# A change to a kernel

A Trainium2 kernel in raw Bass. Each change is traced through the code before it is run; then its result is given, and at the end why.

## The inputs

From the reference program:

~~~python
kernel_name = 'mk_decoder_postln_d1_seqx_r4_33bc7c'
~~~

The reference program's inputs, by name, type and shape:

~~~text
x: float32 [16, 256, 256]
ctx_2048: float32 [16, 77, 512]
L0_attn_Wqkv: float32 [256, 768]
L0_attn_Wproj: float32 [256, 256]
L0_attn_bproj: float32 [256]
L0_xattn_w_qkv: float32 [768, 256]
L0_xattn_w_proj: float32 [256, 256]
L0_xattn_b_proj: float32 [256]
L0_ffn_router_w: float32 [8, 256]
L0_ffn_router_b: float32 [8]
L0_ffn_gate_w: float32 [8, 1024, 256]
L0_ffn_up_w: float32 [8, 1024, 256]
L0_ffn_down_w: float32 [8, 256, 1024]
~~~

## The kernel

This version passes the check below. Parts that the changes do not touch are left out, as marked.

~~~python
import concourse.bass as bass
from concourse import mybir
from contextlib import ExitStack
B, N, C, H, D = 16, 256, 256, 16, 16
NCTX = 77
BAND = 8
P = 128
TT = N // P
KT = C // P
WIN = P + BAND
W0 = [0, N - WIN]
NK = N + NCTX
EPS = 1e-5
SCALE = float(D) ** -0.5
NE, F = 8, 1024
FM = F // P
TM = 256
# ... lines 18 to 23 left out
SPARE = NE * CAP
NSLOT = SPARE + TM
LEVELS = (B * N + TM - 1) // TM
NTOK = B * N // P
# ... lines 28 to 35 stand in the diff
HALVES = 2
SIZES = [P, P, TT * WIN, NE, NE * LEVELS, NE * NE, NTILE * NE, NE, B * TT, TMT]
IDENT, UPPER, MASK, EXPERT, LEVEL, LOWER, TILE, REGION, TOKEN, NOWHERE, NCONST = [sum(SIZES[:i]) for i in range(11)]
CX = C + 4
AT_TOKEN, AT_EXPERT, AT_GATE, AT_MORE = range(C, CX)
class Step:
    def __init__(self, s, par, half, low, high):
        self.s, self.par, self.half, self.low, self.high = s, par, half, low, high
    def since(self, n):
        return self.low >= n
    def before(self, n):
        return self.high < n
def steps(eng, body, total=B, front=4, back=2, chain=None, per_pair=0, lanes=2):
    for s in range(front):
        body(Step(s, s % lanes, s // lanes, s, s))
    turns = (total - front - back) // lanes
    start = chain.at if chain else 0
    with eng.Fori(0, turns) as i:
        if chain:
            chain.at, chain.inside = i * per_pair + start, 0
        for par in range(lanes):
            body(Step(i * lanes + (front + par), par, i + front // lanes, front + par, total - back - lanes + par))
        if chain:
            assert chain.inside == per_pair, chain.inside
    if chain:
        chain.at, chain.inside = start + turns * per_pair, None
    for s in range(total - back, total):
        body(Step(s, s % lanes, s // lanes, s, s))
def alone(eng):
    eng.nop(nofuse=True)
class Chain:
    def __init__(self, eng, sem):
        self.eng, self.sem, self.at, self.inside = eng, sem, 0, None
    def mark(self, ins):
        self.at = self.at + 1
# ... lines 71 to 73 left out
    def wait(self, apart=False):
        self.eng.wait_ge(self.sem, self.at)
        if apart:
            alone(self.eng)
# ... lines 78 to 87 stand in the diff
        def sb(name, shape, dt=fp32):
            return ctx.enter_context(nc.sbuf_tensor(name, shape, dt))
        def sem(name):
            return ctx.enter_context(nc.semaphore(name))
# ... lines 92 to 109 stand in the diff
        block = ctx.enter_context(nc.Block())
        @block.sync
        def _(sp):
            sp.dma_start(w[:], hbm["wqkv"].rearrange("(k p) n -> p k n", p=P)).then_inc(weights_loaded, 16)
            def load(st):
                if st.since(2):
                    sp.wait_ge(v_filled, st.s - 1)
                    sp.wait_ge(low_ready, st.s * 3 - 3)
# ... lines 118 to 122 left out
                             ).then_inc(x_loaded[st.par], 16)
                if st.since(2):
# ... lines 125 to 130 stand in the diff
            def store(st):
                for b, name in ((0, "q1"), (1, "k1")):
# ... lines 133 to 147 stand in the diff
            for par in range(2):
                sp.wait_ge(stored[par], 64 * B // 2)
            sp.wait_ge(kept_loaded, 16 * kept["loads"])
        @block.tensor
        def _(pe):
            pe.wait_ge(weights_loaded, 16)
# ... lines 154 to 160 stand in the diff
                        for k in range(KT):
                            last = nc.tensor.matmul(ps[st.par][b][:, m * N:(m + 1) * N],
# ... lines 163 to 173 left out
        def _(act):
# ... lines 175 to 180 left out
            act.dma_start(kept["const"][:], hbm["const"]).then_inc(kept_loaded, 16)
# ... lines 182 to 223 stand in the diff
            nc.vector.tensor_copy(kept["identb"][:], const[:, IDENT:IDENT + P])
            nc.vector.tensor_copy(kept["trib"][:], const[:, UPPER:UPPER + P])
            nc.vector.tensor_copy(kept["maskb"][:].rearrange("p t n -> p (t n)"), const[:, MASK:MASK + TT * WIN])
            for i in range(2 * TT):
                nc.vector.tensor_copy(kept["iota4"][:, i], const[:, EXPERT:EXPERT + NE])
# ... lines 229 to 261 stand in the diff
    x_out = hbm["x2" if cross else "x1"]
    wide = TT * N if cross else TT * WIN
    tiles = H * TT if cross else H
    chunks = 3 if cross else 2
    ahead = AHEAD if cross else 0
    ctx = ExitStack()
    with ctx:
        def sb(name, shape, dt=fp32):
            return ctx.enter_context(nc.sbuf_tensor(u + name, shape, dt))
        def sem(name):
            return ctx.enter_context(nc.semaphore(u + name))
        def bank(name):
            return ctx.enter_context(nc.psum_tensor(u + name, [P, 512], fp32))
        qs, ks, va = kept["qs"], kept["ks"], kept["va"]
        resid = kept["resid"]
# ... lines 277 to 285 stand in the diff
        on = sb("on", [P, PAIRS, N])
# ... lines 287 to 296 left out
        const, identb, maskb, eps = kept["const"], kept["identb"], kept["maskb"], kept["eps"]
        ident = const[:, IDENT:IDENT + P]
        if cross:
# ... lines 300 to 322 left out
            rowf = sb("rowf", [1, NTILE])
# ... lines 324 to 332 stand in the diff
        sm_bank = [bank(f"sm{i}") for i in range(sms)]
        pv_bank = bank("pv")
        m0 = bank("m0")
# ... lines 336 to 342 stand in the diff
        sm_filled, sm_drained = sem("sm_filled"), sem("sm_drained")
        st_filled, st_drained = sem("st_filled"), sem("st_drained")
        tl_filled, tl_drained = sem("tl_filled"), sem("tl_drained")
        pv_filled, pv_drained, on_ready = sem("pv_filled"), sem("pv_drained"), sem("on_ready")
        nmp_ready, nm_filled, nm_drained = sem("nmp_ready"), sem("nm_filled"), sem("nm_drained")
# ... lines 348 to 359 left out
            zeros_set, tail_ready, padded = sem("zeros_set"), sem("tail_ready"), sem("padded")
# ... lines 361 to 367 stand in the diff
            if st.since(1):
                body(Step(st.s - 1, 1 - st.par, st.half - (1 - st.par), st.low - 1, st.high - 1), *args)
        def following_maximum(body, st, n):
            if n < tiles - ahead and st.before(B - 1):
                body(Step(st.s + 1, 1 - st.par, st.half + st.par, st.low + 1, st.high + 1), ahead + n)
            if tiles - ahead <= n < tiles and st.before(B - 2):
                body(Step(st.s + 2, st.par, st.half + 1, st.low + 2, st.high + 2), n - (tiles - ahead))
        @block.sync
# ... lines 376 to 384 stand in the diff
                    load_qk(sp, hbm, kept, cross, 1, 1, half)
                load_rest(sp, hbm, kept, cross, 1, 1)
            load_maxima(Step(0, 0, 0, 0, 0))
            def store_x(st):
                sp.wait_ge(xn_ready, st.s + 1)
# ... lines 390 to 404 stand in the diff
                sp.dma_start(hbm["sum"][B * N:].rearrange("(t p) n -> p t n", p=P), zeros[:, :, 0:C]).then_inc(padded, 16)
                sp.dma_start(hbm["xs"][SPARE:].rearrange("(t p) n -> p t n", p=P), zeros[:]).then_inc(padded, 16)
                sp.wait_ge(tail_ready, 1)
                for e in range(NE):
                    row = sp.value_load(kept["tail_of"][0:1, e:e + 1], min_val=0, max_val=SPARE - TM)
# ... lines 410 to 412 left out
            def step(st):
                more, behind = st.before(B - 2), not st.before(B - 2) and not cross
                for half in range(HALVES):
                    if more or behind:
                        if cross:
                            sp.wait_ge(tl_filled, st.s * (H // 2) + (half + 1) * (H // 2 // HALVES))
                        else:
                            sp.wait_ge(st_filled, st.s * H + (half + 1) * (H // HALVES))
# ... lines 421 to 450 left out
            else:
                store_projected(last)
                sp.wait_ge(p_stored, 48 * B)
            for par in range(2):
# ... lines 455 to 506 stand in the diff
                    if g == 0:
                        pe.wait_ge(rest_loaded[st.par], (st.half + 1) * (3 if cross else 2) * 16)
                    pe.wait_ge(st_drained, st.s * H + (g + 1) * HU)
                    if cross:
                        pe.wait_ge(tl_drained, st.s * (H // 2) + (g + 1) * (HU // 2))
                    if st.since(1) or g >= 1:
# ... lines 513 to 519 stand in the diff
                        cols, rhs = slice(0, N), pm[:, g % 2, j, c * N:(c + 1) * N]
# ... lines 521 to 526 left out
            def turn_maxima(st):
                pe.wait_ge(nmp_ready, st.s + 1)
                if st.since(1):
                    pe.wait_ge(nm_drained, st.s)
# ... lines 531 to 540 stand in the diff
                    if t == 0:
                        pe.wait_ge(resid_ready, st.s + 1)
                        if cross:
                            pe.wait_ge(nm_drained, st.s + 2 if st.before(B - 1) else B)
                        if st.since(1):
                            pe.wait_ge(rk_drained if cross else v_drained, st.s)
# ... lines 547 to 553 left out
            def turn_x(st):
                pe.wait_ge(xn_ready, st.s + 1)
                if st.since(1) and not cross:
                    pe.wait_ge(res_ready, st.s * 2)
# ... lines 558 to 603 left out
            def step(st):
                nxt = Step(st.s + 1, 1 - st.par, st.half + st.par, st.low + 1, st.high + 1)
                n = 0
                def then(piece, *args):
                    piece(*args)
                    more_maxima()
# ... lines 610 to 614 left out
                def more_maxima():
                    nonlocal n
                    following_maximum(maximum, st, n)
                    n += 1
# ... lines 619 to 628 stand in the diff
                                tail(project, st, t, a)
# ... lines 630 to 668 left out
        def _(act):
            chain = Chain(act, act_seq)
            nc.scalar.preload_act_table_set("natural_log_exp_and_others")
            def probabilities(st, pair):
# ... lines 673 to 675 left out
                for e in range(2):
                    h = pair * 2 + e
                    act.wait_ge(st_filled, st.s * H + (h + 1))
                    nc.scalar.activation(pm[:, g % 2, h % HU], st_bank[e][:, 0:wide], ACT.Exp,
# ... lines 680 to 692 stand in the diff
                    act.wait_ge(lg_filled if cross else v_filled, st.s)
                nc.scalar.copy(xnT[:].rearrange("p k t -> p (k t)"), m1[:]).then_inc(tr_drained, 1)
            def high_q(st):
# ... lines 696 to 711 stand in the diff
            def spread(st):
                act.wait_ge(stats_ready, st.s + 1)
                chain.link(nc.scalar.activation(lnv[:, st.par], mv[:, st.par, :, 1], ACT.Ln, bias=eps[:]))
                nc.scalar.activation(rstd[:, st.par], lnv[:, st.par], ACT.Exp, scale=-0.5).then_inc(rstd_ready, 1)
            def norm(st):
                act.wait_ge(shift_ready, st.s + 1)
                if st.since(2):
                    act.wait_ge(x_stored[st.par], st.half * 16)
                    if cross:
                        act.wait_ge(scattered[st.par], st.half * 64)
# ... lines 722 to 726 left out
            def step(st):
                for pair in range(H // 2):
# ... lines 729 to 741 left out
                    if pair == 7 and not cross:
                        tail(drain_v, st)
                if cross and st.before(B - 1):
                    drain_maxima(Step(st.s + 1, 1 - st.par, st.half + st.par, st.low + 1, st.high + 1))
# ... lines 746 to 755 left out
                drain_v(last)
# ... lines 757 to 770 stand in the diff
                        "p (t n) -> p t n", t=TT), AX.X, negate=True).then_inc(sm_drained, 1)
# ... lines 772 to 779 left out
            def divide(st, g):
                chain.wait()
                at = g % 2 * D
                chain.mark(nc.vector.tensor_tensor(blocks(joined[:])[:, :, at:at + D],
                                                   blocks(turned[:, g % 2])[:, :, 0:D], rden[:, g % 2].to_broadcast([P, N // 32, D]), ALU.mult))
            def turn_back(st, g):
                chain.wait(apart=True)
# ... lines 787 to 801 left out
            def refine(st, n):
# ... lines 803 to 816 left out
                else:
                    nc.vector.scalar_tensor_tensor(shift[:, st.par], mean, -1.0, t1, ALU.mult, ALU.mult
# ... lines 819 to 828 stand in the diff
                residue(st, 1, m1)
            def choose(st, n):
# ... lines 831 to 840 left out
                elif n == 2:
                    chain.wait(apart=True)
# ... lines 843 to 939 left out
            def step(st):
# ... lines 941 to 992 left out
        def _(pool):
            chain = Chain(pool, pool_seq)
            def split_maxima(st):
                pool.wait_ge(sm_drained, st.s * tiles + tiles)
# ... lines 997 to 1018 stand in the diff
                chain.link(nc.gpsimd.tensor_copy(xn[:, st.par, :, AT_TOKEN].bitcast(u32),
                                                 const[:, bass.ds(st.s * TT + TOKEN, TT)]))
# ... lines 1021 to 1029 left out
            def add_bias(st):
                pool.wait_ge(rest_loaded[st.par], (st.half + 1) * (3 if cross else 2) * 16)
                alone(pool)
                nc.gpsimd.tensor_tensor(resid[:, st.par], resid[:, st.par], bias[:], ALU.add).then_inc(resid_ready, 1)
            split_maxima(Step(0, 0, 0, 0, 0))
            def step(st):
# ... lines 1036 to 1050 stand in the diff
    ctx = ExitStack()
    with ctx:
        def sb(name, shape, dt=fp32):
            return ctx.enter_context(nc.sbuf_tensor("e_" + name, shape, dt))
        def sem(name):
            return ctx.enter_context(nc.semaphore("e_" + name))
        def bank(name):
            return ctx.enter_context(nc.psum_tensor("e_" + name, [P, 512], fp32))
# ... lines 1059 to 1094 left out
        def _(sp):
            sp.dma_start(xs[:, 0], slots("xs", 0)).then_inc(xs_loaded[0], 16)
            def load(st):
# ... lines 1098 to 1109 left out
                row = sp.value_load(row_of[0:1, bass.ds(st.s, 1)], min_val=0, max_val=NSLOT - TM)
# ... lines 1111 to 1275 left out
def finish(nc, hbm):
    fp32 = mybir.dt.float32
    ALU, ACT = mybir.AluOpType, mybir.ActivationFunctionType
    ctx = ExitStack()
    with ctx:
        def sb(name, shape, dt=fp32):
            return ctx.enter_context(nc.sbuf_tensor("o_" + name, shape, dt))
        def sem(name):
            return ctx.enter_context(nc.semaphore("o_" + name))
# ... lines 1285 to 1294 left out
        loaded = [sem(f"loaded{i}") for i in range(ROUNDS)]
        stats_ready, rstd_ready, shift_ready = sem("stats_ready"), sem("rstd_ready"), sem("shift_ready")
        out_ready, stored = sem("out_ready"), sem("stored")
# ... lines 1298 to 1301 left out
        def rows(name, i):
# ... lines 1303 to 1357 left out
def program(nc, hbm):
# ... lines 1359 to 1370 stand in the diff
    hbm["x2"] = hbm["sum"][0:B * N].rearrange("(b n) c -> b n c", b=B)
    with ExitStack() as ctx:
        routed = {name: ctx.enter_context(nc.sbuf_tensor(name + "s", [P, n], fp32))
                  for name, n in (("count", NE), ("const", NCONST))}
        routed.update(
            gu_raw=ctx.enter_context(nc.sbuf_tensor("gu_raw", [P, 2, 2, KT, F], fp32)),
            wd_raw=ctx.enter_context(nc.sbuf_tensor("wd_raw", [P, FM, C], fp32)),
            gu_loaded=[ctx.enter_context(nc.semaphore(f"gu_loaded{i}")) for i in range(2)],
            wd_loaded=ctx.enter_context(nc.semaphore("wd_loaded")))
        for name, shape, dt in (("zeros", [P, TMT, CX], fp32), ("expf", [P, NTILE], fp32),
                                ("expert_of", [1, NTILE], i32), ("row_of", [1, NTILE], i32), ("tail_of", [1, NE], i32)):
            routed[name] = ctx.enter_context(nc.sbuf_tensor(name, shape, dt))
        first = ctx.enter_context(ExitStack())
# ... lines 1384 to 1392 stand in the diff
            "wx": keep("wx", [P, KT, 3 * C]),
            "identb": keep("identb", [P, P], bf16),
# ... lines 1395 to 1400 left out
        for which in "12":
            kept["qk_loaded" + which] = [[ctx.enter_context(nc.semaphore(f"qk{which}_loaded{a}{b}"))
                                          for b in range(HALVES)] for a in range(2)]
            kept["rest_loaded" + which] = [ctx.enter_context(nc.semaphore(f"rest{which}_loaded{a}")) for a in range(2)]
        project_first(nc, hbm, kept)
        attention(nc, hbm, kept, cross=False)
        attention(nc, hbm, kept, cross=True)
# ... lines 1408 to 1410 left out
def constants():
# ... lines 1412 to 1416 left out
    for t in range(TT):
        apart = np.abs(t * P + p - (W0[t] + np.arange(WIN)))
# ... lines 1419 to 1428 left out
def kernel(x, ctx_2048, L0_attn_Wqkv, L0_attn_Wproj, L0_attn_bproj, L0_xattn_w_qkv, L0_xattn_w_proj,
# ... lines 1430 to 1435 left out
    def heads_last(a, axis):
        shape = a.shape
# ... lines 1438 to 1444 stand in the diff
        a = np.asarray(a).reshape(NE, F, KT, P)
        return np.ascontiguousarray(a.transpose(0, 3, 2, 1).reshape(NE, P, KT * F))
    def down(a):
        a = np.asarray(a).reshape(NE, C, FM, P)
# ... lines 1449 to 1455 stand in the diff
        "bp2": np.asarray(L0_xattn_b_proj).reshape(1, C),
        "rw": lay(L0_ffn_router_w, 1, 0), "rb": np.asarray(L0_ffn_router_b).reshape(1, NE),
# ... lines 1458 to 1461 left out
    hbm = {n: nc.dram_tensor("in_" + n, a.shape, mybir.dt.from_np(a.dtype), kind="ExternalInput").ap()
           for n, a in arrays.items()}
# ... lines 1464 to 1467 left out
~~~

## The check

Each version is built for the chip and then run in the instruction-level simulator with its race detector on. The run must end, and the outputs must be finite and agree with the reference within bounds. A version can fail by a data race, a semaphore race, a deadlock, NaN or inf, wrong values, a read of memory that it has not written, or a refusal by the build. The simulator fills memory that was never written with NaN and refuses most reads of bytes that still belong to an earlier tile. The race detector takes semaphore waits and drains, with what follows from them, as order. Queue order serves between TensorE's matmuls and transposes, except in the row-tile case below; on another engine it does not order a compute instruction's write after an earlier compute instruction's read, whatever the distance. It also counts as data races, when nothing orders them, two engines on one PSUM bank and 32-partition quadrant, reads included; two matmuls from different row tiles of one tiling mode into one bank and quadrant; and two Pool instructions in which different Q7 cores both read or both write the same 16 partitions, the cores being counted from each operand's start partition. A wait on an engine's compute instruction covers its earlier compute instructions. Most reads of SBUF or PSUM bytes last written under another tensor's name are refused, padding included.

## Change 1, to the kernel above

~~~diff
--- before.py
+++ after.py
@@ -28,8 +28,10 @@
 UNITS, HU = 4, 4
 PAIRS = UNITS // 2
 MASKED = -1e30
-PLANES = {"q": [(0, 3), (0, 2), (0, 1)], "k": [(0, 3), (1, 3), (2, 3)]}
-ROWS = 6 * D
+PLANES = {"q": [(0, 2), (0, 1)], "k": [(0, 1), (0, 2)]}
+ROWS = 3 * D
+LOADS = 8
+NKP = N + P
 AHEAD = 8
 GROUP = 4
 ROUNDS = NTOK // GROUP
@@ -78,10 +80,10 @@
     def link(self, ins, apart=False):
         self.mark(ins)
         self.wait(apart)
-def kept_at(b, plane):
-    return 2 - plane if b else plane
+def row_group(h):
+    return 64 * (h % 2), h // 2
 def project_first(nc, hbm, kept):
-    fp32, bf16 = mybir.dt.float32, mybir.dt.bfloat16
+    fp32, fp32r = mybir.dt.float32, mybir.dt.float32r
     ALU = mybir.AluOpType
     ctx = ExitStack()
     with ctx:
@@ -92,18 +94,16 @@
         w = sb("a_w", [P, KT, 3 * C])
         xT = sb("a_xT", [P, 2, KT, N])
         cT = sb("a_cT", [P, 2, KT * NCTX])
-        res = sb("a_res", [P, 2, 2, KT * N])
-        planes = sb("a_planes", [P, 2, 2, 3, KT * N], bf16)
-        cres = sb("a_cres", [P, 2, KT * NCTX])
-        cplanes = sb("a_cplanes", [P, 2, 3, KT * NCTX], bf16)
-        vo = sb("a_vo", [P, 2, TT, H, 2 * D])
+        planes = sb("a_planes", [P, 2, 2, 2, KT * N], fp32r)
+        cplanes = sb("a_cplanes", [P, 2, 2, KT * NCTX], fp32r)
+        vo = sb("a_vo", [P, 2, TT, C])
         ps = [[ctx.enter_context(nc.psum_tensor(f"a_ps{a}{b}", [P, 512], fp32)) for b in range(3)]
               for a in range(2)]
         weights_loaded, kept_loaded = sem("a_weights_loaded"), sem("a_kept_loaded")
         x_loaded = [sem(f"a_x_loaded{i}") for i in range(2)]
-        ones_set = sem("a_ones_set")
+        ks_set = sem("a_ks_set")
         q_filled, k_filled, v_filled = sem("a_q_filled"), sem("a_k_filled"), sem("a_v_filled")
-        high_ready, res_ready, mid_ready = sem("a_high_ready"), sem("a_res_ready"), sem("a_mid_ready")
+        high_ready = sem("a_high_ready")
         v_ready, low_ready = sem("a_v_ready"), sem("a_low_ready")
         stored = [sem(f"a_stored{i}") for i in range(2)]
         pool_seq = sem("a_pool_seq")
@@ -125,6 +125,8 @@
                     store(Step(st.s - 2, st.par, st.half - 1, st.low - 2, st.high - 2))
                 if st.low == st.high == 3:
                     sp.wait_ge(stored[0], 64)
+                    sp.wait_ge(ks_set, 1)
+                    alone(sp)
                     load_qk(sp, hbm, kept, False, 0, 0, 0)
                 if st.low == st.high == B - 2:
                     load_qk(sp, hbm, kept, False, 0, 0, 1)
@@ -133,15 +135,15 @@
                     sp.wait_ge(low_ready, st.s * 3 + (b + 2))
                     alone(sp)
                     sp.dma_start(hbm[name][bass.ds(st.s, 1)].rearrange("a l (m p) t -> p (a l) m t", p=P),
-                                 planes[:, st.par, b].rearrange("p l (m t) -> p l m t", m=KT)
+                                 planes[:, st.par, b].bitcast(fp32).rearrange("p l (m t) -> p l m t", m=KT)
                                  ).then_inc(stored[st.par], 16)
                 sp.dma_start(hbm["k2"][bass.ds(st.s, 1), :, :, N:].rearrange("a l (m p) t -> p (a l) m t", p=P),
-                             cplanes[:, st.par].rearrange("p l (m t) -> p l m t", m=KT)
+                             cplanes[:, st.par].bitcast(fp32).rearrange("p l (m t) -> p l m t", m=KT)
                              ).then_inc(stored[st.par], 16)
                 sp.wait_ge(v_ready, st.s + 1)
                 alone(sp)
                 sp.dma_start(hbm["v1"][bass.ds(st.s, 1)].rearrange("a (t p) n -> p (a t) n", p=P),
-                             vo[:, st.par].rearrange("p t h d -> p t (h d)")).then_inc(stored[st.par], 16)
+                             vo[:, st.par]).then_inc(stored[st.par], 16)
             steps(sp, load)
             for s in range(B - 2, B):
                 store(Step(s, s % 2, s // 2, s, s))
@@ -154,7 +156,7 @@
             def project(st):
                 pe.wait_ge(x_loaded[st.par], st.half * 32 + 32)
                 if st.since(2):
-                    pe.wait_ge(res_ready, st.s * 3 - 3)
+                    pe.wait_ge(low_ready, st.s * 3 - 3)
                     pe.wait_ge(v_ready, st.s - 1)
                 for b, filled in ((0, q_filled), (1, k_filled)):
                     for m in range(KT):
@@ -182,42 +184,27 @@
             act.dma_start(kept["rw"][:], hbm["rw"].rearrange("(k p) e -> p k e", p=P)).then_inc(kept_loaded, 16)
             for t in range(TT):
                 act.dma_start(kept["rb"][:, t], hbm["rb"].to_broadcast([P, NE])).then_inc(kept_loaded, 16)
-            act.wait_ge(ones_set, 1)
             def split(st):
                 if st.since(2):
                     act.wait_ge(stored[st.par], st.half * 64)
                 act.wait_ge(x_loaded[st.par], st.half * 32 + 32)
-                nc.scalar.copy(cplanes[:, st.par, kept_at(1, 0)], cT[:, st.par]).then_inc(high_ready, 1)
+                nc.scalar.copy(cplanes[:, st.par, 0], cT[:, st.par]).then_inc(high_ready, 1)
                 for b, filled in ((0, q_filled), (1, k_filled)):
                     act.wait_ge(filled, st.s + 1)
-                    nc.scalar.copy(planes[:, st.par, b, kept_at(b, 0)], ps[st.par][b][:]).then_inc(high_ready, 1)
-                act.wait_ge(res_ready, st.s * 3 + 1)
-                nc.scalar.copy(cplanes[:, st.par, kept_at(1, 1)], cres[:, st.par]).then_inc(mid_ready, 1)
-                for b in range(2):
-                    act.wait_ge(res_ready, st.s * 3 + (b + 2))
-                    nc.scalar.copy(planes[:, st.par, b, kept_at(b, 1)], res[:, st.par, b]).then_inc(mid_ready, 1)
+                    nc.scalar.copy(planes[:, st.par, b, 0], ps[st.par][b][:]).then_inc(high_ready, 1)
                 act.wait_ge(v_filled, st.s + 1)
-                nc.scalar.copy(vo[:, st.par, :, :, 0:D],
-                               ps[st.par][2][:].rearrange("p (t h d) -> p t h d", t=TT, h=H)).then_inc(v_ready, 1)
+                nc.scalar.copy(vo[:, st.par].rearrange("p t n -> p (t n)"), ps[st.par][2][:]).then_inc(v_ready, 1)
             steps(act, split)
         @block.vector
         def _(dve):
-            nc.vector.memset(vo[:, :, :, :, D:], 1.0).then_inc(ones_set, 1)
             def split(st):
                 dve.wait_ge(high_ready, st.s * 3 + 1)
-                nc.vector.tensor_tensor(cres[:, st.par], cT[:, st.par], cplanes[:, st.par, kept_at(1, 0)],
-                                        ALU.subtract).then_inc(res_ready, 1)
+                nc.vector.tensor_tensor(cplanes[:, st.par, 1], cT[:, st.par], cplanes[:, st.par, 0], ALU.subtract
+                                        ).then_inc(low_ready, 1)
                 for b in range(2):
                     dve.wait_ge(high_ready, st.s * 3 + (b + 2))
-                    nc.vector.tensor_tensor(res[:, st.par, b], ps[st.par][b][:],
-                                            planes[:, st.par, b, kept_at(b, 0)], ALU.subtract).then_inc(res_ready, 1)
-                dve.wait_ge(mid_ready, st.s * 3 + 1)
-                nc.vector.tensor_tensor(cplanes[:, st.par, kept_at(1, 2)], cres[:, st.par],
-                                        cplanes[:, st.par, kept_at(1, 1)], ALU.subtract).then_inc(low_ready, 1)
-                for b in range(2):
-                    dve.wait_ge(mid_ready, st.s * 3 + (b + 2))
-                    nc.vector.tensor_tensor(planes[:, st.par, b, kept_at(b, 2)], res[:, st.par, b],
-                                            planes[:, st.par, b, kept_at(b, 1)], ALU.subtract).then_inc(low_ready, 1)
+                    nc.vector.tensor_tensor(planes[:, st.par, b, 1], ps[st.par][b][:], planes[:, st.par, b, 0],
+                                            ALU.subtract).then_inc(low_ready, 1)
             steps(dve, split)
             dve.wait_ge(kept_loaded, 16 * kept["loads"])
             const = kept["const"]
@@ -229,33 +216,40 @@
         @block.gpsimd
         def _(pool):
             chain = Chain(pool, pool_seq)
-            chain.link(nc.gpsimd.memset(kept["ks"][ROWS:ROWS + 3], 1.0))
-            chain.link(nc.gpsimd.memset(kept["va"][:, :, :, :, D:], 1.0))
+            ks = kept["ks"]
+            chain.link(nc.gpsimd.memset(ks[:, :, :, NK:], 0.0))
+            for at in (32, 96):
+                chain.link(nc.gpsimd.memset(ks[at:at + 18], 1.0))
+            chain.link(nc.gpsimd.memset(kept["va"][:, :, :, C:], 1.0))
+            pool.nop(nofuse=True).then_inc(ks_set, 1)
             chain.link(nc.gpsimd.memset(kept["onesb"][:], 1.0))
             chain.link(nc.gpsimd.memset(kept["eps"][:], EPS))
             chain.link(nc.gpsimd.memset(kept["count"][:], 0.0))
 def load_qk(sp, hbm, kept, cross, s, par, half):
-    hs = slice(half * H // HALVES, (half + 1) * H // HALVES)
+    gs = slice(half * H // 2 // HALVES, (half + 1) * H // 2 // HALVES)
     which, keys = ("2", NK) if cross else ("1", N)
     for name, dst, n in (("q", kept["qs"], N), ("k", kept["ks"], keys)):
-        view, row = hbm[name + which].rearrange("s l (d h) t -> s (l d) h t", h=H), 0
-        for lo, hi in PLANES[name]:
-            sp.dma_start(dst[row:row + (hi - lo) * D, par, hs, 0:n],
-                         view[bass.ds(s, 1), lo * D:hi * D, hs].rearrange("a p h t -> p (a h) t")
-                         ).then_inc(kept["qk_loaded" + which][par][half], 16)
-            row += (hi - lo) * D
+        view = hbm[name + which].rearrange("s l (d g e) t -> s e (l d) g t", g=H // 2, e=2)
+        for e in range(2):
+            row = 64 * e
+            for lo, hi in PLANES[name]:
+                sp.dma_start(dst[row:row + (hi - lo) * D, par, gs, 0:n],
+                             view[bass.ds(s, 1), e, lo * D:hi * D, gs].rearrange("a p g t -> p (a g) t")
+                             ).then_inc(kept["qk_loaded" + which][par][half], 16)
+                row += (hi - lo) * D
 def load_rest(sp, hbm, kept, cross, s, par):
     which = "2" if cross else "1"
     loaded, va = kept["rest_loaded" + which][par], kept["va"]
-    sp.dma_start(va[:, par, 0:TT].rearrange("p t h d -> p t (h d)"),
+    sp.dma_start(va[:, par, 0:TT, 0:C],
                  hbm["v" + which][bass.ds(s, 1)].rearrange("a (t p) n -> p (a t) n", p=P)).then_inc(loaded, 16)
     sp.dma_start(kept["resid"][:, par], hbm["x1" if cross else "x"][bass.ds(s, 1)].rearrange(
         "a (t p) n -> p (a t) n", p=P)).then_inc(loaded, 16)
     if cross:
-        sp.dma_start(va[0:NCTX, par, TT, :, 0:D], hbm["ctx"][bass.ds(s, 1), :, C:].rearrange(
-            "a p (h d) -> p (a h) d", h=H)).then_inc(loaded, 16)
+        sp.dma_start(va[0:NCTX, par, TT, 0:C], hbm["ctx"][bass.ds(s, 1)].rearrange("a p n -> p (a n)")
+                     ).then_inc(loaded, 16)
 def attention(nc, hbm, kept, cross):
     fp32, bf16, i32, u32 = mybir.dt.float32, mybir.dt.bfloat16, mybir.dt.int32, mybir.dt.uint32
+    fp32r = mybir.dt.float32r
     ALU, ACT, AX = mybir.AluOpType, mybir.ActivationFunctionType, mybir.AxisListType
     u = "c_" if cross else "b_"
     keys = NK if cross else N
@@ -277,9 +271,8 @@
         pm = sb("pm", [P, 2, HU, wide])
         pt = sb("pt", [NCTX, 2, HU, N]) if cross else None
         nm = sb("nm", [P, 2, H, TT])
-        nmr = sb("nmr", [P, 2, TT, H])
-        nmp = sb("nmp", [P, 2, TT, 3, H], bf16)
-        nmT = sb("nmT", [3 * H, 2, N], bf16)
+        nmp = sb("nmp", [P, 2, TT, 2, H], fp32r)
+        nmT = sb("nmT", [2 * H, 2, N])
         turned = sb("turned", [P, 2, N])
         rden = sb("rden", [P, 2, N // 32, 1])
         joined = sb("joined", [P, N])
@@ -324,9 +317,8 @@
             tailf = sb("tailf", [1, NE])
         else:
             w = kept["wx"]
-            res = sb("res", [P, 2, KT * N])
-            planes = sb("planes", [P, 2, 3, KT * N], bf16)
-            vo = sb("vo", [P, TT, H, 2 * D])
+            planes = sb("planes", [P, 2, 2, KT * N], fp32r)
+            vo = sb("vo", [P, TT, C])
         st_bank = [bank(f"st{i}") for i in range(2)]
         tl_bank = bank("tl")
         sms = 3 if cross else 2
@@ -336,7 +328,6 @@
         m1 = m0 if cross else bank("m1")
         mx_bank = m0 if cross else tl_bank
         rk_at = TT * NE if cross else 0
-        ones_set = sem("ones_set")
         which = "2" if cross else "1"
         qk_loaded, rest_loaded = kept["qk_loaded" + which], kept["rest_loaded" + which]
         nm_loaded = [sem(f"nm_loaded{i}") for i in range(2)]
@@ -361,7 +352,7 @@
         else:
             q_filled, k_filled, v_filled = sem("q_filled"), sem("k_filled"), sem("v_filled")
             high_ready, res_ready = sem("high_ready"), sem("res_ready")
-            v_drained, planes_ready = sem("v_drained"), sem("planes_ready")
+            v_drained = sem("v_drained")
             p_stored = sem("p_stored")
         block = ctx.enter_context(nc.Block())
         def tail(body, st, *args):
@@ -376,9 +367,11 @@
         def _(sp):
             def load_maxima(st):
                 sp.wait_ge(nm_drained, st.s + 1)
-                for pl in range(3):
-                    sp.dma_start(qs[ROWS + pl:ROWS + pl + 1, st.par], nmT[pl * H:pl * H + H, st.par]
-                                 ).then_inc(nm_loaded[st.par], 16)
+                for pl in range(2):
+                    for e in range(2):
+                        row, at = 64 * e + ROWS + pl, pl * H + e * (H // 2)
+                        sp.dma_start(qs[row:row + 1, st.par], nmT[at:at + H // 2, st.par]
+                                     ).then_inc(nm_loaded[st.par], 16)
             if not cross:
                 load_rest(sp, hbm, kept, cross, 0, 0)
                 for half in range(HALVES):
@@ -390,15 +383,15 @@
                 sp.dma_start(x_out[bass.ds(st.s, 1)].rearrange("a (t p) n -> p (a t) n", p=P), xn[:, st.par, :, 0:C]
                              ).then_inc(x_stored[st.par], 16)
             def store_projected(st):
-                sp.wait_ge(planes_ready, st.s * 2 + 2)
+                sp.wait_ge(res_ready, st.s * 2 + 2)
                 for b, name in ((0, "q2"), (1, "k2")):
                     sp.dma_start(hbm[name][bass.ds(st.s, 1), :, :, 0:N].rearrange(
-                        "a l (m p) t -> p (a l) m t", p=P), planes[:, b].rearrange(
+                        "a l (m p) t -> p (a l) m t", p=P), planes[:, b].bitcast(fp32).rearrange(
                         "p l (m t) -> p l m t", m=KT)).then_inc(p_stored, 16)
                 sp.wait_ge(v_drained, st.s + 1)
                 alone(sp)
                 sp.dma_start(hbm["v2"][bass.ds(st.s, 1)].rearrange("a (t p) n -> p (a t) n", p=P),
-                             vo[:].rearrange("p t h d -> p t (h d)")).then_inc(p_stored, 16)
+                             vo[:]).then_inc(p_stored, 16)
             def pad_regions():
                 sp.wait_ge(zeros_set, 1)
                 zeros = kept["zeros"]
@@ -455,52 +448,61 @@
                 sp.wait_ge(x_stored[par], 16 * B // 2)
         @block.tensor
         def _(pe):
+            def heads(a, st, h, rows, lo, n):
+                at, g = row_group(h)
+                return a[at:at + rows, st.par, g, lo:lo + n].bitcast(fp32r)
             def maximum(st, n):
-                h, t = (n // TT, n % TT) if cross else (n, 0)
+                h, t = (n // 4 * 2 + n % 2, n % 4 // 2) if cross else (n, 0)
                 if h % (H // HALVES) == 0 and t == 0:
-                    pe.wait_ge(qk_loaded[st.par][h // (H // HALVES)], (st.half + 1) * 6 * 16)
+                    pe.wait_ge(qk_loaded[st.par][h // (H // HALVES)], (st.half + 1) * LOADS * 16)
                 if st.since(1) or n >= sms:
                     last = n - sms if n >= sms else (tiles - 1) // sms * sms + n - (0 if n <= (tiles - 1) % sms else sms) - tiles
                     pe.wait_ge(sm_drained, st.s * tiles + (last + 1))
                 out = sm_bank[n % sms]
                 if cross:
-                    last = nc.tensor.matmul(out[:, 0:NK], qs[0:ROWS, st.par, h, t * P:(t + 1) * P],
-                                            ks[0:ROWS, st.par, h, 0:NK], start=True, stop=True)
+                    last = nc.tensor.matmul(out[:, 0:NK + 1], heads(qs, st, h, ROWS, t * P, P),
+                                            heads(ks, st, h, ROWS, 0, NK + 1), start=True, stop=True)
                 else:
                     nc.tensor.matmul(out[:, 0:TT * WIN], identb[:], maskb[:], start=True, stop=False,
                                      skip_group_check=True)
                     for t in range(TT):
                         last = nc.tensor.matmul(
-                            out[:, t * WIN:(t + 1) * WIN], qs[0:ROWS, st.par, h, t * P:(t + 1) * P],
-                            ks[0:ROWS, st.par, h, W0[t]:W0[t] + WIN], start=False, stop=(t == TT - 1),
+                            out[:, t * WIN:(t + 1) * WIN], heads(qs, st, h, ROWS, t * P, P),
+                            heads(ks, st, h, ROWS, W0[t], WIN), start=False, stop=(t == TT - 1),
                             skip_group_check=True)
                 last.then_inc(sm_filled, 1)
             def scores(st, h):
                 if h == 0:
-                    pe.wait_ge(nm_loaded[st.par], st.half * 48 + 48)
+                    pe.wait_ge(nm_loaded[st.par], st.half * 64 + 64)
                 if st.since(1) or h >= 2:
                     pe.wait_ge(st_drained, st.s * H + (h - 1))
                 out = st_bank[h % 2]
-                if cross:
-                    for c in range(TT):
-                        last = nc.tensor.matmul(out[:, c * N:(c + 1) * N], ks[:, st.par, h, c * P:(c + 1) * P],
-                                                qs[:, st.par, h], start=True, stop=True)
-                else:
-                    nc.tensor.matmul(out[:, 0:TT * WIN], identb[:], maskb[:], start=True, stop=False,
-                                     skip_group_check=True)
-                    for c in range(TT):
-                        last = nc.tensor.matmul(
-                            out[:, c * WIN:(c + 1) * WIN], ks[:, st.par, h, c * P:(c + 1) * P],
-                            qs[:, st.par, h, W0[c]:W0[c] + WIN], start=False, stop=(c == TT - 1),
-                            skip_group_check=True)
+                nc.tensor.matmul(out[:, 0:TT * WIN], identb[:], maskb[:], start=True, stop=False,
+                                 skip_group_check=True)
+                for c in range(TT):
+                    last = nc.tensor.matmul(
+                        out[:, c * WIN:(c + 1) * WIN], heads(ks, st, h, ROWS + 2, c * P, P),
+                        heads(qs, st, h, ROWS + 2, W0[c], WIN), start=False, stop=(c == TT - 1),
+                        skip_group_check=True)
                 last.then_inc(st_filled, 1)
+            def scores_pair(st, pair, c):
+                if pair == 0 and c == 0:
+                    pe.wait_ge(nm_loaded[st.par], st.half * 64 + 64)
+                for e in range(2):
+                    h = 2 * pair + e
+                    if c == 0 and (st.since(1) or pair >= 1):
+                        pe.wait_ge(st_drained, st.s * H + (h - 1))
+                    last = nc.tensor.matmul(st_bank[e][:, c * N:(c + 1) * N], heads(ks, st, h, ROWS + 2, c * P, P),
+                                            heads(qs, st, h, ROWS + 2, 0, N), start=True, stop=True)
+                    if c == TT - 1:
+                        last.then_inc(st_filled, 1)
             def scores_context(st, pair):
                 if st.since(1) or pair >= 1:
                     pe.wait_ge(tl_drained, st.s * (H // 2) + pair)
-                for e in range(2):
-                    last = nc.tensor.matmul(tl_bank[0:NCTX, e * N:(e + 1) * N],
-                                            ks[:, st.par, pair * 2 + e, N:], qs[:, st.par, pair * 2 + e],
-                                            start=True, stop=True)
+                for i in range(2):
+                    h = pair // 2 * HU + pair % 2 + 2 * i
+                    last = nc.tensor.matmul(tl_bank[:, i * N:(i + 1) * N], heads(ks, st, h, ROWS + 2, N, P),
+                                            heads(qs, st, h, ROWS + 2, 0, N), start=True, stop=True)
                 last.then_inc(tl_filled, 1)
             def weigh(st, g, c):
                 if c == 0:
@@ -513,7 +515,7 @@
                         pe.wait_ge(pv_drained, st.s * UNITS + g)
                 for j in range(HU):
                     kc = NCTX if c == TT else P
-                    lhsT = va[0:kc, st.par, c, g * HU + j]
+                    lhsT = va[0:kc, st.par, c].rearrange("p (d h) -> p d h", h=H)[:, :, g * HU + j]
                     if c == TT:
                         cols, rhs = slice(0, N), pt[:, g % 2, j]
                     elif cross:
@@ -531,10 +533,9 @@
                 if cross and st.since(2):
                     pe.wait_ge(lg_drained, st.s - 1)
                 alone(pe)
-                out = mx_bank[0:3 * H, 0:N // 2].bitcast(bf16)
                 for t in range(TT):
-                    last = nc.tensor.transpose(out[:, t * P:(t + 1) * P],
-                                               nmp[:, st.par, t].rearrange("p l h -> p (l h)"), identb[:])
+                    last = nc.tensor.transpose(mx_bank[0:2 * H, t * P:(t + 1) * P],
+                                               nmp[:, st.par, t].bitcast(fp32).rearrange("p l h -> p (l h)"), ident)
                 last.then_inc(nm_filled, 1)
             def project(st, t, a):
                 if a == 0:
@@ -619,10 +620,15 @@
                 for pair in range(H // 2):
                     if pair == 6 and not cross and st.before(B - 1):
                         turn_maxima(nxt)
-                    then(scores, st, 2 * pair)
-                    then(scores, st, 2 * pair + 1)
                     if cross:
+                        scores_pair(st, pair, 0)
+                        more_maxima()
+                        more_maxima()
+                        scores_pair(st, pair, 1)
                         scores_context(st, pair)
+                    else:
+                        then(scores, st, 2 * pair)
+                        then(scores, st, 2 * pair + 1)
                     if pair == 0:
                         for t in range(TT):
                             for a in range(PAIRS):
@@ -680,13 +686,13 @@
                                          scale=SCALE).then_inc(st_drained, 1)
                 if cross:
                     act.wait_ge(tl_filled, st.s * (H // 2) + (pair + 1))
-                    nc.scalar.activation(pt[:, g % 2, pair % 2 * 2:pair % 2 * 2 + 2], tl_bank[0:NCTX].rearrange(
-                        "p (e t) -> p e t", e=2), ACT.Exp, scale=SCALE).then_inc(tl_drained, 1)
+                    nc.scalar.activation(pt[:, g % 2].rearrange("p (i e) t -> p e i t", e=2)[:, pair % 2], tl_bank[0:NCTX].rearrange(
+                        "p (i t) -> p i t", i=2), ACT.Exp, scale=SCALE).then_inc(tl_drained, 1)
             def drain_maxima(st):
                 act.wait_ge(nm_filled, st.s + 1)
                 if st.since(2):
-                    act.wait_ge(nm_loaded[st.par], st.half * 48)
-                nc.scalar.copy(nmT[:, st.par], mx_bank[0:3 * H, 0:N // 2].bitcast(bf16)).then_inc(nm_drained, 1)
+                    act.wait_ge(nm_loaded[st.par], st.half * 64)
+                nc.scalar.copy(nmT[:, st.par], mx_bank[0:2 * H, 0:N]).then_inc(nm_drained, 1)
             def drain_x(st):
                 act.wait_ge(tr_filled, st.s + 1)
                 if st.since(1):
@@ -696,16 +702,13 @@
                 if st.since(1):
                     act.wait_ge(p_stored, st.s * 48)
                 act.wait_ge(q_filled, st.s + 1)
-                nc.scalar.copy(planes[:, 0, kept_at(0, 0)], m0[:]).then_inc(high_ready, 1)
+                nc.scalar.copy(planes[:, 0, 0], m0[:]).then_inc(high_ready, 1)
             def high_k(st):
                 act.wait_ge(k_filled, st.s + 1)
-                nc.scalar.copy(planes[:, 1, kept_at(1, 0)], m1[:]).then_inc(high_ready, 1)
+                nc.scalar.copy(planes[:, 1, 0], m1[:]).then_inc(high_ready, 1)
             def drain_v(st):
-                if not st.since(1):
-                    act.wait_ge(ones_set, 1)
                 act.wait_ge(v_filled, st.s + 1)
-                nc.scalar.copy(vo[:, :, :, 0:D], m0[:].rearrange("p (t h d) -> p t h d", t=TT, h=H)
-                               ).then_inc(v_drained, 1)
+                nc.scalar.copy(vo[:].rearrange("p t n -> p (t n)"), m0[:]).then_inc(v_drained, 1)
             def gates(st):
                 act.wait_ge(gap_ready, st.s + 1)
                 nc.scalar.activation(egap[:], gap[:], ACT.Exp).then_inc(egap_ready, 1)
@@ -757,14 +760,13 @@
         @block.vector
         def _(dve):
             chain = Chain(dve, dve_seq)
-            if not cross:
-                nc.vector.memset(vo[:, :, :, D:], 1.0).then_inc(ones_set, 1)
             def maximum(st, n):
                 if n == 0 and st.since(2):
                     dve.wait_ge(nmp_ready, st.s - 1)
                 dve.wait_ge(sm_filled, st.s * tiles + (n + 1))
                 if cross:
-                    nc.vector.reduce_max(nm[:, st.par, n // TT, n % TT:n % TT + 1], sm_bank[n % sms][:, 0:NK], AX.X,
+                    h, t = n // 4 * 2 + n % 2, n % 4 // 2
+                    nc.vector.reduce_max(nm[:, st.par, h, t:t + 1], sm_bank[n % sms][:, 0:NK], AX.X,
                                          negate=True).then_inc(sm_drained, 1)
                 else:
                     nc.vector.reduce_max(nm[:, st.par, n], sm_bank[n % sms][:, 0:TT * WIN].rearrange(
@@ -819,10 +821,7 @@
                                                    ).then_inc(shift_ready, 1)
             def residue(st, b, out):
                 dve.wait_ge(high_ready, st.s * 2 + (b + 1))
-                if st.since(1):
-                    dve.wait_ge(planes_ready, st.s * 2)
-                nc.vector.tensor_tensor(res[:, b], out[:], planes[:, b, kept_at(b, 0)], ALU.subtract
-                                        ).then_inc(res_ready, 1)
+                nc.vector.tensor_tensor(planes[:, b, 1], out[:], planes[:, b, 0], ALU.subtract).then_inc(res_ready, 1)
             def residue_q(st):
                 residue(st, 0, m0)
             def residue_k(st):
@@ -997,22 +996,10 @@
                 if st.since(2):
                     pool.wait_ge(nm_filled, st.s - 1)
                 alone(pool)
-                v = nm[:, st.par].rearrange("p h t -> p t h")
-                chain.link(nc.gpsimd.tensor_copy(nmp[:, st.par, :, 0], v))
-                chain.link(nc.gpsimd.tensor_tensor(nmr[:, st.par], v, nmp[:, st.par, :, 0], ALU.subtract), apart=True)
-                chain.link(nc.gpsimd.tensor_copy(nmp[:, st.par, :, 1], nmr[:, st.par]))
-                nc.gpsimd.tensor_tensor(nmp[:, st.par, :, 2], nmr[:, st.par], nmp[:, st.par, :, 1],
-                                        ALU.subtract).then_inc(nmp_ready, 1)
-            def low(st):
-                for b in range(2):
-                    pool.wait_ge(res_ready, st.s * 2 + (b + 1))
-                    if st.since(1) and b == 0:
-                        pool.wait_ge(p_stored, st.s * 48)
-                    alone(pool)
-                    chain.link(nc.gpsimd.tensor_copy(planes[:, b, kept_at(b, 1)], res[:, b]))
-                    nc.gpsimd.tensor_tensor(planes[:, b, kept_at(b, 2)], res[:, b], planes[:, b, kept_at(b, 1)],
-                                            ALU.subtract
-                                            ).then_inc(planes_ready, 1)
+                v = nm[:, st.par].rearrange("p (g e) t -> p t e g", e=2)
+                high, low = (nmp[:, st.par, :, l].rearrange("p t (e g) -> p t e g", e=2) for l in range(2))
+                chain.link(nc.gpsimd.tensor_copy(high, v), apart=True)
+                nc.gpsimd.tensor_tensor(low, v, high, ALU.subtract).then_inc(nmp_ready, 1)
             def scatter(st):
                 pool.wait_ge(xn_ready, st.s + 1)
                 alone(pool)
@@ -1036,15 +1023,14 @@
                 add_bias(st)
                 if st.before(B - 1):
                     split_maxima(Step(st.s + 1, 1 - st.par, st.half + st.par, st.low + 1, st.high + 1))
-                tail(scatter if cross else low, st)
-            steps(pool, step, chain=chain, per_pair=8 if cross else 10)
+                if cross:
+                    tail(scatter, st)
+            steps(pool, step, chain=chain, per_pair=4 if cross else 2)
             last = Step(B - 1, 1, B // 2 - 1, B - 1, B - 1)
             if cross:
                 scatter(last)
                 for par in range(2):
                     pool.wait_ge(scattered[par], 64 * B // 2)
-            else:
-                low(last)
 def experts(nc, hbm, kept):
     fp32, fp32r, i32, u32 = mybir.dt.float32, mybir.dt.float32r, mybir.dt.int32, mybir.dt.uint32
     ALU, ACT, AX = mybir.AluOpType, mybir.ActivationFunctionType, mybir.AxisListType
@@ -1359,12 +1345,12 @@
     fp32, bf16, i32 = mybir.dt.float32, mybir.dt.bfloat16, mybir.dt.int32
     def scratch(name, shape, dt=fp32):
         hbm[name] = nc.dram_tensor("scratch_" + name, shape, dt, kind="Internal").ap()
-    scratch("q1", [B, 3, C, N], bf16)
-    scratch("k1", [B, 3, C, N], bf16)
-    scratch("v1", [B, N, H * 2 * D])
-    scratch("q2", [B, 3, C, N], bf16)
-    scratch("k2", [B, 3, C, NK], bf16)
-    scratch("v2", [B, N, H * 2 * D])
+    scratch("q1", [B, 2, C, N])
+    scratch("k1", [B, 2, C, N])
+    scratch("v1", [B, N, C])
+    scratch("q2", [B, 2, C, N])
+    scratch("k2", [B, 2, C, NK])
+    scratch("v2", [B, N, C])
     scratch("x1", [B, N, C])
     scratch("sum", [B * N + TM, C])
     scratch("xs", [NSLOT, CX])
@@ -1384,9 +1370,9 @@
         def keep(name, shape, dt=fp32):
             return first.enter_context(nc.sbuf_tensor(name, shape, dt))
         kept = {
-            "qs": keep("qs", [ROWS + 3, 2, H, N], bf16),
-            "ks": keep("ks", [ROWS + 3, 2, H, NK], bf16),
-            "va": keep("va", [P, 2, TT + 1, H, 2 * D]),
+            "qs": keep("qs", [64 + ROWS + 2, 2, H // 2, N]),
+            "ks": keep("ks", [64 + ROWS + 2, 2, H // 2, NKP]),
+            "va": keep("va", [P, 2, TT + 1, 2 * C]),
             "resid": keep("resid", [P, 2, TT, C]),
             "wp1": keep("wp1", [P, PAIRS, C]), "wp2": keep("wp2", [P, PAIRS, C]),
             "bp1": keep("bp1", [P, TT, C]), "bp2": keep("bp2", [P, TT, C]),
@@ -1438,7 +1424,7 @@
         a = a.reshape(*shape[:axis], H, D, *shape[axis + 1:])
         return np.ascontiguousarray(np.swapaxes(a, axis, axis + 1)).reshape(shape)
     def qkv(a):
-        return np.concatenate([heads_last(a[:, :C], 1), heads_last(a[:, C:2 * C], 1), a[:, 2 * C:]], axis=1)
+        return np.concatenate([heads_last(a[:, :C], 1), heads_last(a[:, C:2 * C], 1), heads_last(a[:, 2 * C:], 1)], axis=1)
     def project(a):
         return np.ascontiguousarray(a.reshape(PAIRS, 2, HU, D, C).transpose(2, 1, 3, 0, 4).reshape(P, PAIRS, C))
     def up(a):
@@ -1449,7 +1435,7 @@
         return np.ascontiguousarray(a.transpose(0, 3, 2, 1).reshape(NE, P, FM * C))
     arrays = {
         "x": np.ascontiguousarray(x), "xT": lay(x, 0, 2, 1),
-        "ctx": np.ascontiguousarray(ctx_2048), "ckT": heads_last(np.transpose(np.asarray(ctx_2048)[:, :, :C], (0, 2, 1)), 1),
+        "ctx": heads_last(np.asarray(ctx_2048)[:, :, C:], 2), "ckT": heads_last(np.transpose(np.asarray(ctx_2048)[:, :, :C], (0, 2, 1)), 1),
         "wqkv": qkv(np.asarray(L0_attn_Wqkv)), "wp1": project(np.asarray(L0_attn_Wproj)),
         "bp1": np.asarray(L0_attn_bproj).reshape(1, C),
         "wx": qkv(np.transpose(np.asarray(L0_xattn_w_qkv), (1, 0))), "wp2": project(lay(L0_xattn_w_proj, 1, 0)),
~~~

### Trace

1. Hunks in order.
 - Constants: `PLANES` becomes two planes, `ROWS` 48, `LOADS` 8, `NKP` 384.
 - `row_group` replaces `kept_at`.
 - project_first: `planes`, `cplanes` become fp32r high/low; `vo` loses its ones; `ones_set`, `res_ready`, `mid_ready` go, `ks_set` comes; PE and DVE waits move to `low_ready`.
 - Pool: memsets of `ks` and `va`.
 - `load_qk`: eight DMAs per half. `load_rest`: heads-last v and ctx.
 - attention: `nmp` fp32r, `nmT` fp32; four maxima DMAs; `store_projected` waits `res_ready`.
 - PE: row-grouped `maximum`, `scores`, `scores_pair`, `scores_context`; strided `lhsT`; fp32 transpose.
 - ACT and DVE: drains, `pt` order, tile order. Pool: two-plane split, `low` gone, `per_pair` 4/2.
 - Scratch, kept shapes and host layouts follow.

2. Are the planes paired correctly? q rows are (0,2),(0,1): high, low, high in rows 0-47. k rows are (0,1),(0,2): high, high, low. The products are qh·kh, ql·kh, qh·kl. The view splits C as `(d g e)`; `heads_last` puts channel d*16+h with h=2g+e, so e selects row group 64*(h%2). l stride is C times row length, D times the d stride, so `(l d)` merges. The pairing is right.

3. Does every row read get written? `scores` reads 50 rows from 0 or 64. Rows 0-47 come from DMA; q rows 48, 49 from `load_maxima`; k rows 48, 49 from `ks[at:at+18]` at 32 and 96, i.e. 32-49 and 96-113. Columns NK:384 are zeroed first, then rows 32-49 there become 1.0. Cross `maximum` computes 334 columns but DVE reduces 0:NK; `scores_context` produces 128 rows but ACT reads 0:NCTX. The pad ones are finite and discarded.

4. Could the ones memset land over loaded k rows 32-47? Each memset is linked on `pool_seq`, so `pool.nop(nofuse=True).then_inc(ks_set, 1)` follows a wait for the last. SP at step 3 waits `ks_set` 1 before its first `load_qk`. Overlapping Pool memsets start at partitions 0 and 32, thus different cores, but the link's wait lies between. Later loads of `ks` follow on the same SP.

5. project_first handshakes. At s=2 PE waits `low_ready` 3: all three DVE subtractions of step 0, each after `high_ready`, so ACT's reads of those banks are past. SP's load waits the same value before overwriting `cT`. ACT at s=2 waits `stored[0]` 64, four stores. At a middle s=8 the values are 21 and 256; at s=15, 42 and, for par 1, 448. DVE's low write follows ACT's high write, hence the same store wait. Stores wait `low_ready` s*3+2 and s*3+3, which cover both planes.

6. Maxima path. Pool writes position e*8+g; the transpose yields nmT row pl*16+e*8+g; SP sends rows `at:at+8` to row 64e+48+pl, ordered by g. Four DMAs make 64 per step; `scores` waits half*64+64 and `drain_maxima` half*64. The transpose takes fp32 data, fp32 `ident`, fp32 PSUM: dtypes agree. The Pool operands need three free dimensions; the Trainium skill describes tensor_tensor with three 3-D patterns, and `v` has t, e, g. The form fits.

7. Pool chain count. Self: one link per step, two lanes, 2. Before it was 3+2 per step, 10, matching the old constant. Cross: split 1 plus scatter 1, 4; before 3+1, 8. Both agree with the assertion.

8. Do different row tiles meet in one bank unordered? Self `maximum` uses bank n%2 with row group h%2, equal; `scores` likewise. Cross `maximum` has three banks: n=0 (h=0, row 0) and n=3 (h=1, row 64) share bank 0. At n=3 PE waits `sm_drained` for tile 0, and DVE reduced it only after `sm_filled`. At n=31 it waits tile 28. At n=0 of step s: last = 30+0-0-32 = -2, count s*32-1, tile 30, which is the last in bank 0. Ordered.

9. `scores_context`: pair 0 takes heads 0 and 2, pair 1 heads 1 and 3, pair 7 heads 13 and 15, so one fill stays in one row group. The next pair waits `tl_drained`. ACT writes j=2i+e with e=pair%2: pair 1 gives j=1, 3, matching heads and `weigh`. Pairs 0-3 cover heads 0-7, so SP's half reload after four `tl_filled` counts remains sound.

10. `scores_pair`: e=0 goes to bank 0 from row 0, e=1 to bank 1 from row 64. For pair 1, e=1 waits s*16+2, which drains head 1. At pair 0 of s=1, waits are 15 and 16. Both c writes of a bank use one row tile and separate columns. `st_filled` increments e=0 then e=1; the Trainium skill states that matmuls complete in program order even over row tiles, so h+1 names the right head. Two maxima now sit after both drain waits; those need only scores already issued in the preceding pair, so no cycle shows, though ACT's pm wait is left out.

11. The self mask matmul spans 128 rows, then a 64-row tile accumulates in the same bank. That differs in tiling mode, so it is not the pair the check names; queue order is then relied on. This is the riskiest ordering.

12. Cross tile map: n=16 gives h=8, t=0, so the second half's load wait of 128 (8·16) fires before any head 8 read; DVE uses the same map.

13. V path: column d*16+h, strided lhsT takes d 0-31; d 16-31 lies at C: and is 1.0. ctx and the v weights are heads-last on the host, so head outputs keep their d order. `rest_loaded` counts stay 2 and 3.

14. Self tail: `high_q` waits `p_stored` s*48 before rewriting `planes`; high_k follows on ACT, DVE's low follows `high_ready`. `store_projected` waits both residues.

15. Space: `ks` grows 21312 to 24576 bytes, `nmT` 1 KiB, `nmp` 128, `nmr` frees 256; `qs` and `va` are unchanged. Cross grows 4160 bytes; the total cannot be formed.

16. fp32r legality: counts 334, 136, 256 are even and M is 128. Data was rounded on writing and carried as fp32; whether the builder objects to the bitcast is not stated by the Trainium skill. No fault is established. The riskiest new access is the row-64 tile reusing an sm bank, closed by `pe.wait_ge(sm_drained, st.s * tiles + (last + 1))`. The forecast is a pass.

Verdict before the run: it passes the check (chance of passing: 75 in 100).

### Result

The version passed the check. It also gave the right result on a Trainium2 chip.

## Why change 1 passed

A near version failed with a data race:

~~~text
PsumBankConflict: PSUM bank conflict (core 0): PE WRITE(c_tl) and the earlier PE WRITE(c_tl) both use PSUM bank 2, partitions 0-31, and nothing orders them: the earlier instruction is PE instruction #2673 and engine PE is only synchronized with PE instructions through #2665. PSUM collision: two Tensor Engine matmuls from different row tiles (stationary operands at SBUF partitions 0 and 64, tiling mode 64x128) write the same PSUM bank quadrant (partitions 0-127 and 0-127) without ordering. The PE array runs different row tiles of one tiling mode concurrently; on trn2 this is NRT error 1004 (PSUM_COLLISION) at 4 or more fp32 columns per matmul and silently wrong sums at 1-2 columns.
[cut]
~~~

From that version to this one (the hunks that bear on the fault; 3 others are left out):

~~~diff
--- before.py
+++ after.py
@@ -478,24 +478,30 @@
                     pe.wait_ge(st_drained, st.s * H + (h - 1))
                 out = st_bank[h % 2]
-                if cross:
-                    for c in range(TT):
-                        last = nc.tensor.matmul(out[:, c * N:(c + 1) * N], heads(ks, st, h, ROWS + 2, c * P, P),
-                                                heads(qs, st, h, ROWS + 2, 0, N), start=True, stop=True)
-                else:
-                    nc.tensor.matmul(out[:, 0:TT * WIN], identb[:], maskb[:], start=True, stop=False,
-                                     skip_group_check=True)
-                    for c in range(TT):
-                        last = nc.tensor.matmul(
-                            out[:, c * WIN:(c + 1) * WIN], heads(ks, st, h, ROWS + 2, c * P, P),
-                            heads(qs, st, h, ROWS + 2, W0[c], WIN), start=False, stop=(c == TT - 1),
-                            skip_group_check=True)
+                nc.tensor.matmul(out[:, 0:TT * WIN], identb[:], maskb[:], start=True, stop=False,
+                                 skip_group_check=True)
+                for c in range(TT):
+                    last = nc.tensor.matmul(
+                        out[:, c * WIN:(c + 1) * WIN], heads(ks, st, h, ROWS + 2, c * P, P),
+                        heads(qs, st, h, ROWS + 2, W0[c], WIN), start=False, stop=(c == TT - 1),
+                        skip_group_check=True)
                 last.then_inc(st_filled, 1)
+            def scores_pair(st, pair, c):
+                if pair == 0 and c == 0:
+                    pe.wait_ge(nm_loaded[st.par], st.half * 64 + 64)
+                for e in range(2):
+                    h = 2 * pair + e
+                    if c == 0 and (st.since(1) or pair >= 1):
+                        pe.wait_ge(st_drained, st.s * H + (h - 1))
+                    last = nc.tensor.matmul(st_bank[e][:, c * N:(c + 1) * N], heads(ks, st, h, ROWS + 2, c * P, P),
+                                            heads(qs, st, h, ROWS + 2, 0, N), start=True, stop=True)
+                    if c == TT - 1:
+                        last.then_inc(st_filled, 1)
             def scores_context(st, pair):
                 if st.since(1) or pair >= 1:
                     pe.wait_ge(tl_drained, st.s * (H // 2) + pair)
-                for e in range(2):
-                    last = nc.tensor.matmul(tl_bank[:, e * N:(e + 1) * N],
-                                            heads(ks, st, pair * 2 + e, ROWS + 2, N, P),
-                                            heads(qs, st, pair * 2 + e, ROWS + 2, 0, N), start=True, stop=True)
+                for i in range(2):
+                    h = pair // 2 * HU + pair % 2 + 2 * i
+                    last = nc.tensor.matmul(tl_bank[:, i * N:(i + 1) * N], heads(ks, st, h, ROWS + 2, N, P),
+                                            heads(qs, st, h, ROWS + 2, 0, N), start=True, stop=True)
                 last.then_inc(tl_filled, 1)
             def weigh(st, g, c):
@@ -676,6 +687,6 @@
                 if cross:
                     act.wait_ge(tl_filled, st.s * (H // 2) + (pair + 1))
-                    nc.scalar.activation(pt[:, g % 2, pair % 2 * 2:pair % 2 * 2 + 2], tl_bank[0:NCTX].rearrange(
-                        "p (e t) -> p e t", e=2), ACT.Exp, scale=SCALE).then_inc(tl_drained, 1)
+                    nc.scalar.activation(pt[:, g % 2].rearrange("p (i e) t -> p e i t", e=2)[:, pair % 2], tl_bank[0:NCTX].rearrange(
+                        "p (i t) -> p i t", i=2), ACT.Exp, scale=SCALE).then_inc(tl_drained, 1)
             def drain_maxima(st):
                 act.wait_ge(nm_filled, st.s + 1)
~~~

The change places even heads at partition 0 and odd heads at 64 (`return 64 * (h % 2), h // 2`), so two heads now sit in different row tiles. The easiest break is one PSUM bank filled by two heads in a row. `scores_context` does fill `tl_bank` twice with no wait between. The line that keeps it right is `h = pair // 2 * HU + pair % 2 + 2 * i`: pair 0 takes heads 0 and 2, pair 1 heads 1 and 3, so both matmuls of a fill share one row tile, and `tl_drained` separates fills.

The near version used `pair * 2 + e`, heads of both row tiles, in that bank. Its message names two PE writes of `c_tl`, stationary operands at partitions 0 and 64, tiling mode 64x128, unordered. The PSUM page states the same rule: different row tiles may not access one bank at the same time, and software must order them. ACT's `"p (i e) t -> p e i t"` view puts the new head order back in `pt`.

`scores_pair` gives each `e` its own `st_bank[e]`; reuse of an sm bank by another row tile waits on `sm_drained`.

The trace in hindsight. The forecast was right. Step 9 decided it, with step 8 for the sm banks and step 10 for the st banks. One clause of step 1 is false: in project_first only PE's wait moves to `low_ready`. DVE still waits `high_ready`, its `mid_ready` waits go, and its subtractions now increment `low_ready`. Step 5 reads this correctly, so the verdict is not touched. Step 11 leans on a guess: the mask matmul spans 128 rows and the 64-row tiles then accumulate in its bank, with "queue order is then relied on". The pass and the correct chip result settle that doubt for this kernel, and the `bitcast(fp32r)` doubt of step 16. They also settle the space sum that step 15 could not form. Step 10 left ACT's pm wait open because its lines are left out; the completed run shows no deadlock there. The bank and semaphore values in steps 8 to 10 recount correctly.

To carry over. When a change moves matmul operands to different start partitions, list for each PSUM bank the row tile of every write, and check that two writes from different row tiles of one tiling mode into one bank and quadrant have a wait or an explicit drain between them.
